# Loading all embedding ids and the dense features once at the start, with the ids kept resident in SBUF for the gathers

A Trainium2 kernel in raw Bass, reviewed for correctness before it was run.

## The reference

~~~python
import numpy as np
import jax
import jax.numpy as jnp
def _softmax(x, axis=-1):
    return jax.nn.softmax(x, axis=axis)
def _gelu(x):
    return jax.nn.gelu(x, approximate=True)
def _silu(x):
    return jax.nn.silu(x)
def _sigmoid(x):
    return jax.nn.sigmoid(x)
def _layernorm(x, axis=-1, eps=1e-05):
    m = jnp.mean(x, axis=axis, keepdims=True)
    v = jnp.var(x, axis=axis, keepdims=True)
    return (x - m) / jnp.sqrt(v + eps)
def _scatter_add(tgt, idx, src, axis=0):
    return tgt.at[idx].add(src)
def _segment_sum(src, seg, n):
    return jax.ops.segment_sum(src, seg, n)
kernel_name = 'mk_dlrm_tower_d1_rec_r8_22454a'
def setup_inputs(seed: int=0):
    np.random.seed(seed)
    _w = jnp.asarray
    def _rec_inputs():
        import jax
        import jax.numpy as jnp
        _tk = jax.random.key(seed)
        dense_ctx = jax.random.normal(jax.random.fold_in(_tk, 190), (1024, 16), jnp.float32)
        ids = jnp.stack([jax.random.randint(jax.random.fold_in(_tk, 200 + f), (1024,), 0, v, jnp.int32) for f, v in enumerate([12500, 125000, 12500, 12500, 1000, 1250, 1250, 1250, 125000, 1250, 1250, 1250, 1000, 1000, 12500, 1000, 1000, 125000, 1000, 1000, 12500, 12500, 1250, 1250, 1000, 12500, 125000, 12500, 12500, 1000, 1000, 125000])], axis=1)
        tbl_0 = 0.05 * jax.random.normal(jax.random.fold_in(_tk, 500 + 0), (12500, 16), jnp.float32)
        tbl_1 = 0.05 * jax.random.normal(jax.random.fold_in(_tk, 500 + 1), (125000, 16), jnp.float32)
        tbl_2 = 0.05 * jax.random.normal(jax.random.fold_in(_tk, 500 + 2), (12500, 16), jnp.float32)
        tbl_3 = 0.05 * jax.random.normal(jax.random.fold_in(_tk, 500 + 3), (12500, 16), jnp.float32)
        tbl_4 = 0.05 * jax.random.normal(jax.random.fold_in(_tk, 500 + 4), (1000, 16), jnp.float32)
        tbl_5 = 0.05 * jax.random.normal(jax.random.fold_in(_tk, 500 + 5), (1250, 16), jnp.float32)
        tbl_6 = 0.05 * jax.random.normal(jax.random.fold_in(_tk, 500 + 6), (1250, 16), jnp.float32)
        tbl_7 = 0.05 * jax.random.normal(jax.random.fold_in(_tk, 500 + 7), (1250, 16), jnp.float32)
        tbl_8 = 0.05 * jax.random.normal(jax.random.fold_in(_tk, 500 + 8), (125000, 16), jnp.float32)
        tbl_9 = 0.05 * jax.random.normal(jax.random.fold_in(_tk, 500 + 9), (1250, 16), jnp.float32)
        tbl_10 = 0.05 * jax.random.normal(jax.random.fold_in(_tk, 500 + 10), (1250, 16), jnp.float32)
        tbl_11 = 0.05 * jax.random.normal(jax.random.fold_in(_tk, 500 + 11), (1250, 16), jnp.float32)
        tbl_12 = 0.05 * jax.random.normal(jax.random.fold_in(_tk, 500 + 12), (1000, 16), jnp.float32)
        tbl_13 = 0.05 * jax.random.normal(jax.random.fold_in(_tk, 500 + 13), (1000, 16), jnp.float32)
        tbl_14 = 0.05 * jax.random.normal(jax.random.fold_in(_tk, 500 + 14), (12500, 16), jnp.float32)
        tbl_15 = 0.05 * jax.random.normal(jax.random.fold_in(_tk, 500 + 15), (1000, 16), jnp.float32)
        tbl_16 = 0.05 * jax.random.normal(jax.random.fold_in(_tk, 500 + 16), (1000, 16), jnp.float32)
        tbl_17 = 0.05 * jax.random.normal(jax.random.fold_in(_tk, 500 + 17), (125000, 16), jnp.float32)
        tbl_18 = 0.05 * jax.random.normal(jax.random.fold_in(_tk, 500 + 18), (1000, 16), jnp.float32)
        tbl_19 = 0.05 * jax.random.normal(jax.random.fold_in(_tk, 500 + 19), (1000, 16), jnp.float32)
        tbl_20 = 0.05 * jax.random.normal(jax.random.fold_in(_tk, 500 + 20), (12500, 16), jnp.float32)
        tbl_21 = 0.05 * jax.random.normal(jax.random.fold_in(_tk, 500 + 21), (12500, 16), jnp.float32)
        tbl_22 = 0.05 * jax.random.normal(jax.random.fold_in(_tk, 500 + 22), (1250, 16), jnp.float32)
        tbl_23 = 0.05 * jax.random.normal(jax.random.fold_in(_tk, 500 + 23), (1250, 16), jnp.float32)
        tbl_24 = 0.05 * jax.random.normal(jax.random.fold_in(_tk, 500 + 24), (1000, 16), jnp.float32)
        tbl_25 = 0.05 * jax.random.normal(jax.random.fold_in(_tk, 500 + 25), (12500, 16), jnp.float32)
        tbl_26 = 0.05 * jax.random.normal(jax.random.fold_in(_tk, 500 + 26), (125000, 16), jnp.float32)
        tbl_27 = 0.05 * jax.random.normal(jax.random.fold_in(_tk, 500 + 27), (12500, 16), jnp.float32)
        tbl_28 = 0.05 * jax.random.normal(jax.random.fold_in(_tk, 500 + 28), (12500, 16), jnp.float32)
        tbl_29 = 0.05 * jax.random.normal(jax.random.fold_in(_tk, 500 + 29), (1000, 16), jnp.float32)
        tbl_30 = 0.05 * jax.random.normal(jax.random.fold_in(_tk, 500 + 30), (1000, 16), jnp.float32)
        tbl_31 = 0.05 * jax.random.normal(jax.random.fold_in(_tk, 500 + 31), (125000, 16), jnp.float32)
        _rk = jax.random.fold_in(_tk, 7)
        W_top1 = 0.0693375 * jax.random.normal(jax.random.fold_in(_tk, 801), (208, 512), jnp.float32)
        W_top2 = 0.0441942 * jax.random.normal(jax.random.fold_in(_tk, 802), (512, 256), jnp.float32)
        W_top3 = 0.0625 * jax.random.normal(jax.random.fold_in(_tk, 803), (256, 1), jnp.float32)
        b_top1 = jnp.zeros((512,), jnp.float32)
        b_top2 = jnp.zeros((256,), jnp.float32)
        return (dense_ctx, ids, tbl_0, tbl_1, tbl_2, tbl_3, tbl_4, tbl_5, tbl_6, tbl_7, tbl_8, tbl_9, tbl_10, tbl_11, tbl_12, tbl_13, tbl_14, tbl_15, tbl_16, tbl_17, tbl_18, tbl_19, tbl_20, tbl_21, tbl_22, tbl_23, tbl_24, tbl_25, tbl_26, tbl_27, tbl_28, tbl_29, tbl_30, tbl_31, W_top1, b_top1, W_top2, b_top2, W_top3)
    dense_ctx, ids, tbl_0, tbl_1, tbl_2, tbl_3, tbl_4, tbl_5, tbl_6, tbl_7, tbl_8, tbl_9, tbl_10, tbl_11, tbl_12, tbl_13, tbl_14, tbl_15, tbl_16, tbl_17, tbl_18, tbl_19, tbl_20, tbl_21, tbl_22, tbl_23, tbl_24, tbl_25, tbl_26, tbl_27, tbl_28, tbl_29, tbl_30, tbl_31, W_top1, b_top1, W_top2, b_top2, W_top3 = _rec_inputs()
    def _L0_rec_setup():
        import jax, jax.numpy as jnp
        import numpy as np
        B, M, D = (2048, 32, 16)
        LAYERS = [64, 64, 64]
        key = jax.random.key(seed)
        ks = jax.random.split(key, 4)
        inp = {'embeddings': jax.random.normal(ks[0], (B, M, D), dtype=jnp.float32)}
        hk_1 = M
        for i, hk in enumerate(LAYERS):
            scale = (2.0 / (M * hk_1 + hk)) ** 0.5
            inp[f'W{i}'] = jax.random.normal(ks[i + 1], (M, hk_1, hk), dtype=jnp.float32) * scale
            hk_1 = hk
        return inp
    _L0_rec_all = _L0_rec_setup()
    _L0_rec_in = {k: v for k, v in _L0_rec_all.items() if k in ('W0', 'W1', 'W2')}
    del _L0_rec_all
    return {'dense_ctx': dense_ctx, 'ids': ids, 'tbl_0': tbl_0, 'tbl_1': tbl_1, 'tbl_2': tbl_2, 'tbl_3': tbl_3, 'tbl_4': tbl_4, 'tbl_5': tbl_5, 'tbl_6': tbl_6, 'tbl_7': tbl_7, 'tbl_8': tbl_8, 'tbl_9': tbl_9, 'tbl_10': tbl_10, 'tbl_11': tbl_11, 'tbl_12': tbl_12, 'tbl_13': tbl_13, 'tbl_14': tbl_14, 'tbl_15': tbl_15, 'tbl_16': tbl_16, 'tbl_17': tbl_17, 'tbl_18': tbl_18, 'tbl_19': tbl_19, 'tbl_20': tbl_20, 'tbl_21': tbl_21, 'tbl_22': tbl_22, 'tbl_23': tbl_23, 'tbl_24': tbl_24, 'tbl_25': tbl_25, 'tbl_26': tbl_26, 'tbl_27': tbl_27, 'tbl_28': tbl_28, 'tbl_29': tbl_29, 'tbl_30': tbl_30, 'tbl_31': tbl_31, 'W_top1': W_top1, 'b_top1': b_top1, 'W_top2': W_top2, 'b_top2': b_top2, 'W_top3': W_top3, 'L0_rec_W0': _L0_rec_in['W0'], 'L0_rec_W1': _L0_rec_in['W1'], 'L0_rec_W2': _L0_rec_in['W2']}
def reference(dense_ctx, ids, tbl_0, tbl_1, tbl_2, tbl_3, tbl_4, tbl_5, tbl_6, tbl_7, tbl_8, tbl_9, tbl_10, tbl_11, tbl_12, tbl_13, tbl_14, tbl_15, tbl_16, tbl_17, tbl_18, tbl_19, tbl_20, tbl_21, tbl_22, tbl_23, tbl_24, tbl_25, tbl_26, tbl_27, tbl_28, tbl_29, tbl_30, tbl_31, W_top1, b_top1, W_top2, b_top2, W_top3, L0_rec_W0, L0_rec_W1, L0_rec_W2):
    import jax
    import jax.numpy as jnp
    def _L0_rec_ref(embeddings, W0, W1, W2):
        import jax, jax.numpy as jnp
        import numpy as np
        B, M, D = (2048, 32, 16)
        LAYERS = [64, 64, 64]
        x0 = embeddings
        xk = x0
        outs = []
        for W in (W0, W1, W2):
            xk = jax.nn.relu(jnp.einsum('bmd,bhd,mhk->bkd', x0, xk, W))
            outs.append(jnp.sum(xk, axis=2))
        return jnp.concatenate(outs, axis=1)
    e = jnp.stack([tbl_0[ids[:, 0]], tbl_1[ids[:, 1]], tbl_2[ids[:, 2]], tbl_3[ids[:, 3]], tbl_4[ids[:, 4]], tbl_5[ids[:, 5]], tbl_6[ids[:, 6]], tbl_7[ids[:, 7]], tbl_8[ids[:, 8]], tbl_9[ids[:, 9]], tbl_10[ids[:, 10]], tbl_11[ids[:, 11]], tbl_12[ids[:, 12]], tbl_13[ids[:, 13]], tbl_14[ids[:, 14]], tbl_15[ids[:, 15]], tbl_16[ids[:, 16]], tbl_17[ids[:, 17]], tbl_18[ids[:, 18]], tbl_19[ids[:, 19]], tbl_20[ids[:, 20]], tbl_21[ids[:, 21]], tbl_22[ids[:, 22]], tbl_23[ids[:, 23]], tbl_24[ids[:, 24]], tbl_25[ids[:, 25]], tbl_26[ids[:, 26]], tbl_27[ids[:, 27]], tbl_28[ids[:, 28]], tbl_29[ids[:, 29]], tbl_30[ids[:, 30]], tbl_31[ids[:, 31]]], axis=1)
    z = _L0_rec_ref(e, L0_rec_W0, L0_rec_W1, L0_rec_W2)
    z = z.reshape(z.shape[0], -1)
    h = jnp.concatenate([z, dense_ctx], axis=1)
    h = jnp.maximum(h @ W_top1 + b_top1, 0.0)
    h = jnp.maximum(h @ W_top2 + b_top2, 0.0)
    y = h @ W_top3
    return y
_drawn_inputs = setup_inputs
def setup_inputs(seed=0):
    import zlib
    import numpy as np
    out = dict(_drawn_inputs(seed))
    spreads = {'b_top1': (0.0, 2.0), 'b_top2': (0.0, 0.8)}
    factors = {'tbl_0': 8.0,
     'tbl_1': 8.0,
     'tbl_2': 8.0,
     'tbl_3': 8.0,
     'tbl_4': 8.0,
     'tbl_5': 8.0,
     'tbl_6': 8.0,
     'tbl_7': 8.0,
     'tbl_8': 8.0,
     'tbl_9': 8.0,
     'tbl_10': 8.0,
     'tbl_11': 8.0,
     'tbl_12': 8.0,
     'tbl_13': 8.0,
     'tbl_14': 8.0,
     'tbl_15': 8.0,
     'tbl_16': 8.0,
     'tbl_17': 8.0,
     'tbl_18': 8.0,
     'tbl_19': 8.0,
     'tbl_20': 8.0,
     'tbl_21': 8.0,
     'tbl_22': 8.0,
     'tbl_23': 8.0,
     'tbl_24': 8.0,
     'tbl_25': 8.0,
     'tbl_26': 8.0,
     'tbl_27': 8.0,
     'tbl_28': 8.0,
     'tbl_29': 8.0,
     'tbl_30': 8.0,
     'tbl_31': 8.0,
     'L0_rec_W0': 3.465,
     'L0_rec_W1': 8.0,
     'L0_rec_W2': 8.0,
     'dense_ctx': 7.3}
    for name, (base, spread) in spreads.items():
        noise = np.random.default_rng([zlib.crc32(name.encode()), seed]).standard_normal(out[name].shape)
        drawn = base * np.exp(spread * noise) if base else spread * noise
        out[name] = jnp.asarray(drawn.astype(out[name].dtype))
    for name, factor in factors.items():
        out[name] = (out[name] * factor).astype(out[name].dtype)
    return out
~~~

## The kernel before

This version passed the check below.

~~~python
from contextlib import ExitStack
import concourse.bass as bass
from concourse import mybir
F32 = mybir.dt.float32
I32 = mybir.dt.int32
ALU = mybir.AluOpType
ACT = mybir.ActivationFunctionType
AX_X = mybir.AxisListType.X
P = 128
BATCH = 1024
FIELDS = 32
DIM = 16
HK = 64
LAYERS = 3
TILES = BATCH // P
PAIRS = 2 * TILES
D_CHUNK = 4
CHUNK = D_CHUNK * P
WIDE = 2 * CHUNK
ROWS = FIELDS * DIM
STEPS = FIELDS // 2
Q = P // FIELDS
SHIFT_TILES = 4
WRAP = Q * SHIFT_TILES
ROW_TILES = ROWS // P
POOL_STEPS = {(0, 1): (4, 9, 14), (0, 2): (5, 10, 14), (1, 1): (4, 9, 14), (1, 2): (3, 6, 9, 12, 15)}
POOL_STEPS_FIRST = {(0, 1): (), (0, 2): (), (1, 1): (7, 15), (1, 2): (5, 11)}
PHASES = tuple(POOL_STEPS)
DVE_RING, POOL_RING = 5, 2
GATHERED_AFTER = {(0, 1): (4, 4, 4), (0, 2): (2, 3, 3), (1, 1): (4, 4, 4), (1, 2): (0, 0, 0, 0, 0)}
L0_EARLY = {10: (0,), 12: (1,)}
L0_LATE = (2, 3)
BLOCK = 4
FIRST_STEP = {1: 0, 2: 2 * BLOCK}
H1, H2 = 512, 256
HALF = 512
REST = HK + DIM
MLP_LOADS = 16 * 6
def pool_steps(it, h, layer):
    first = isinstance(it, int) and it == 0
    return (POOL_STEPS_FIRST if first else POOL_STEPS)[h, layer]
def dve_steps(it, h, layer):
    return tuple(t for t in range(STEPS) if t not in pool_steps(it, h, layer))
def in_tile(steps, it, h, layer):
    return sum(len(steps(it, *phase)) for phase in PHASES[:PHASES.index((h, layer))])
def made_before(steps, it, h, layer):
    whole = [sum(len(steps(i, *phase)) for phase in PHASES) for i in (0, 1)]
    if isinstance(it, int) and it == 0:
        return in_tile(steps, it, h, layer)
    return whole[1] * (it - 1) + (whole[0] + in_tile(steps, it, h, layer))
assert sum(map(sum, GATHERED_AFTER.values())) == FIELDS
for _ring, _steps in ((DVE_RING, dve_steps), (POOL_RING, pool_steps)):
    assert all(sum(len(_steps(i, *phase)) for phase in PHASES) % _ring == 0 for i in (0, 1))
def cin_tower(nc, dense_ctx, ids, tables, w_top1, b_top1, w_top2, b_top2, w_top3,
              w0_ab, w0_ba, w0_diag, w1, w2, ident, out):
    with ExitStack() as ctx:
        def sb(name, shape, dt=F32):
            return ctx.enter_context(nc.sbuf_tensor(name, shape, dt))
        def psum(name, shape):
            return ctx.enter_context(nc.psum_tensor(name, shape, F32))
        def sem(name):
            return ctx.enter_context(nc.semaphore(name))
        x0_rows = nc.dram_tensor("x0_rows", (TILES * (FIELDS + WRAP), DIM * P), F32, kind="Internal").ap()
        x0_wide = sb("x0_wide", [P, 6, BLOCK * WIDE])
        dve_ring = sb("dve_ring", [P, DVE_RING, WIDE])
        pool_ring = sb("pool_ring", [P, POOL_RING, WIDE])
        l0_ring = sb("l0_ring", [P, SHIFT_TILES, WIDE])
        gathered = sb("gathered", [P, ROWS])
        x0_t = sb("x0_t", [P, ROW_TILES, P])
        x0_rot = sb("x0_rot", [P, WIDE])
        x0_shift = sb("x0_shift", [P, SHIFT_TILES, WIDE])
        squares = sb("squares", [FIELDS, WIDE])
        x_sb = [sb(f"x_sb{l}", [P, WIDE]) for l in range(2)]
        layer_out = sb("layer_out", [P, LAYERS, 2, CHUNK])
        z_half = sb("z_half", [P, P])
        z_low = sb("z_low", [HK, P])
        features = sb("features", [P, 2, BATCH])
        w0_sb = sb("w0_sb", [P, SHIFT_TILES, HK])
        w0d_sb = sb("w0d_sb", [FIELDS, HK])
        w_sb = [sb(f"w_sb{l}", [P, STEPS, HK]) for l in (1, 2)]
        ident_sb = sb("ident_sb", [P, P])
        idx = sb("idx", [P, FIELDS], I32)
        dense = sb("dense", [P, TILES, DIM])
        acc = [psum(f"acc{i}", [P, CHUNK]) for i in range(2)]
        x_ps = [psum(f"x_ps{l}", [P, WIDE]) for l in range(2)]
        x0_rot_ps = psum("x0_rot_ps", [P, WIDE])
        gathered1 = pool_ring[:, 0, 0:ROWS]
        w0b_sb = pool_ring[:, 1, 0:SHIFT_TILES * HK].rearrange("p (t k) -> p t k", k=HK)
        free0 = x0_wide[:, 0:2, :].rearrange("p a n -> p (a n)")
        free1 = x0_wide[:, 2:4, :].rearrange("p a n -> p (a n)")
        taken = [0]
        def mlp(n, rows=P):
            taken[0] += n
            return free0[0:rows, taken[0] - n:taken[0]]
        wt1 = mlp(2 * H1).rearrange("p (c j) -> p c j", c=2)
        wt2 = mlp(H1 // P * H2).rearrange("p (c j) -> p c j", j=H2)
        wt3 = mlp(H2 // P)
        b1 = mlp(H1 // P)
        b2 = mlp(H2 // P)
        y_sb = mlp(BATCH, 1)
        h1 = free1[:, 0:H1 // P * BATCH].rearrange("p (c n) -> p c n", n=BATCH)
        h2 = free1[:, H1 // P * BATCH:(H1 + H2) // P * BATCH].rearrange("p (c n) -> p c n", n=BATCH)
        weights = sem("weights")
        weights_b = sem("weights_b")
        w0_added = sem("w0_added")
        idx_loaded = sem("idx_loaded")
        first_gathered = [sem(f"first_gathered{j}") for j in range(ROW_TILES)]
        rows_gathered = sem("rows_gathered")
        turned_made = sem("turned_made")
        x0_t_made = sem("x0_t_made")
        x0_staged = sem("x0_staged")
        rot_loaded = sem("rot_loaded")
        shift_loaded = sem("shift_loaded")
        rot_ps_made = sem("rot_ps_made")
        squares_made = sem("squares_made")
        x0_loaded = [sem(f"x0_loaded{i}") for i in range(6)]
        l0_made = sem("l0_made")
        l0_used = sem("l0_used")
        dve_made = sem("dve_made")
        dve_used = sem("dve_used")
        pool_made = sem("pool_made")
        pool_used = sem("pool_used")
        layer_done = [sem(f"layer_done{l}") for l in range(LAYERS)]
        x_ps_made = [sem(f"x_ps_made{l}") for l in range(2)]
        x_sb_made = [sem(f"x_sb_made{l}") for l in range(2)]
        layer_out_made = sem("layer_out_made")
        z_half_made = sem("z_half_made")
        z_low_made = sem("z_low_made")
        z_made = sem("z_made")
        dense_loaded = sem("dense_loaded")
        mlp_loaded = sem("mlp_loaded")
        dense_turned = sem("dense_turned")
        dense_made = sem("dense_made")
        mlp_done = sem("mlp_done")
        h1_made = sem("h1_made")
        h2_made = sem("h2_made")
        y_made = sem("y_made")
        y_written = sem("y_written")
        def out_count(layer, p):
            if layer == 0:
                return 1 if isinstance(p, int) and p == 0 else 3 * p
            if isinstance(p, int) and p == PAIRS - 1:
                return 3 * p + (2 if layer == 1 else 3)
            return 3 * p + (2 if layer == 1 else 4)
        def block_slot(h, block):
            return 2 * h + block if block < 2 else 2 + block
        def block_loads(it, h, block):
            return 32 * (it + 1) if block < 2 else 32 * (2 * it + h + 1)
        def staged(tile):
            first = 16 * (ROW_TILES + WRAP * DIM // P)
            return first + 32 * tile
        def rows_of(tile):
            return x0_rows[bass.ts(tile, FIELDS + WRAP), :]
        def turned(j):
            first = j % 2 * CHUNK + j // 2 * P
            return x0_rot_ps[:, first:first + P]
        def step_at(layer, t):
            return (FIRST_STEP[layer] + t) % STEPS
        def x0_step(h, layer, t):
            t = step_at(layer, t)
            return x0_wide[:, block_slot(h, t // BLOCK), (t % BLOCK) * WIDE:(t % BLOCK + 1) * WIDE]
        def iterations(eng, body):
            body(0)
            with eng.Fori(1, TILES - 2) as it:
                body(it)
            body(TILES - 2)
            body(TILES - 1)
        def there(it, ahead):
            return not isinstance(it, int) or it + ahead < TILES
        block = ctx.enter_context(nc.Block())
        @block.sync
        def _(sp):
            def load_idx(tile):
                sp.dma_start(idx[:], ids[bass.ts(tile, P), :]).then_inc(idx_loaded, 16)
            def stage(tile, parts):
                rows = rows_of(tile).rearrange("f (d b) -> (f d) b", b=P).rearrange("(j p) b -> p j b", p=P)
                for first, src in ((0, parts), (ROW_TILES, [j for j in parts if j < WRAP * DIM // P])):
                    if src:
                        dst = rows[:, first + src[0]:first + src[-1] + 1, :]
                        sp.dma_start(dst, x0_t[:, src[0]:src[-1] + 1, :]).then_inc(x0_staged, 16)
            def load_block(tile, h, blk):
                slot = block_slot(h, blk)
                rows = rows_of(tile)[2 * BLOCK * blk:2 * BLOCK * (blk + 1), h * WIDE:(h + 1) * WIDE]
                rows = rows.rearrange("(t a) n -> a t n", a=2)
                for a in range(2):
                    dst = x0_wide[a * HK:(a + 1) * HK, slot, :].rearrange("p (t n) -> p t n", n=WIDE)
                    src = rows[a].unsqueeze(0).broadcast_to([HK, BLOCK, WIDE])
                    sp.dma_start(dst, src).then_inc(x0_loaded[slot], 16)
            def load_rot(tile, h):
                for q in range(Q):
                    rows = rows_of(tile)[q:q + FIELDS, h * WIDE:(h + 1) * WIDE]
                    sp.dma_start(x0_rot[q * FIELDS:(q + 1) * FIELDS, :], rows).then_inc(rot_loaded, 16)
            def load_shift(tile, h):
                for q in range(Q):
                    rows = rows_of(tile)[Q:, h * WIDE:(h + 1) * WIDE]
                    row = rows.ap[0][0]
                    src = bass.AP(rows.tensor, rows.offset, [[row, FIELDS], [Q * row, SHIFT_TILES], list(rows.ap[1])])
                    sp.dma_start(x0_shift[q * FIELDS:(q + 1) * FIELDS, :, :], src).then_inc(shift_loaded, 16)
            def block_read(it, h, blk):
                last = (BLOCK * blk - FIRST_STEP[2]) % STEPS + BLOCK
                def through(steps):
                    return made_before(steps, it, h, 2) + sum(t < last for t in steps(it, h, 2))
                sp.wait_ge(dve_made, through(dve_steps))
                sp.nop(nofuse=True)
                if not isinstance(it, int) or through(pool_steps) > 0:
                    sp.wait_ge(pool_made, through(pool_steps))
            def load_operands(tile, h, p):
                if h == 0:
                    sp.wait_ge(x0_staged, staged(tile))
                    sp.nop(nofuse=True)
                sp.wait_ge(squares_made, p + 2)
                sp.nop(nofuse=True)
                load_rot(tile, h)
                sp.wait_ge(l0_made, SHIFT_TILES * (p + 2))
                sp.nop(nofuse=True)
                load_shift(tile, h)
            load_idx(0)
            sp.dma_start(dense[:], dense_ctx.rearrange("(t p) f -> p t f", p=P)).then_inc(dense_loaded, 16)
            sp.dma_start(ident_sb[:], ident).then_inc(weights, 16)
            sp.dma_start(w0_sb[:], w0_ab).then_inc(weights, 16)
            sp.dma_start(w0d_sb[:], w0_diag).then_inc(weights, 16)
            sp.dma_start(w_sb[0][:], w1.rearrange("m h k -> (m h) k").rearrange("(t p) k -> p t k", p=P)).then_inc(weights, 16)
            sp.dma_start(w_sb[1][:], w2.rearrange("m h k -> (m h) k").rearrange("(t p) k -> p t k", p=P)).then_inc(weights, 16)
            sp.dma_start(w0b_sb[:], w0_ba).then_inc(weights_b, 16)
            for j in range(ROW_TILES):
                sp.wait_ge(x0_t_made, j + 1)
                stage(0, [j])
                sp.wait_ge(x0_staged, 16 * (j + 1 + min(j + 1, WRAP * DIM // P)))
                if j < ROW_TILES - 1:
                    load_block(0, 0, j)
            load_idx(1)
            load_rot(0, 0)
            load_shift(0, 0)
            load_block(0, 0, ROW_TILES - 1)
            sp.wait_ge(squares_made, 1)
            load_rot(0, 1)
            sp.wait_ge(l0_made, SHIFT_TILES)
            load_shift(0, 1)
            load_block(0, 1, 0)
            load_block(0, 1, 1)
            sp.wait_ge(rows_gathered, 16 * FIELDS)
            load_idx(2)
            def body(it):
                for h in range(2):
                    p = 2 * it + h
                    start = h == 0 and isinstance(it, int) and it == 0
                    if h == 0 and not start and there(it, 2):
                        sp.wait_ge(rows_gathered, 16 * FIELDS * (it + 1))
                        load_idx(it + 2)
                    if not start and there(it, 1):
                        load_operands(it + 1, h, p)
                    for blk in (2, 3):
                        if h == 0 or there(it, 1):
                            block_read(it, h, blk)
                            load_block(it + h, 1 - h, blk)
                        if blk == 2 and (start or h == 1 and there(it, 2)):
                            sp.wait_ge(x0_t_made, ROW_TILES + it + h + 1)
                            stage(it + h + 1, list(range(ROW_TILES)))
                    if start:
                        load_operands(it + 1, h, p)
                    if there(it, 1):
                        for blk in (0, 1):
                            block_read(it, h, blk)
                            load_block(it + 1, h, blk)
            iterations(sp, body)
            block_read(TILES - 1, 0, 1)
            sp.dma_start(wt1[:, 0, :], w_top1[0:P, :]).then_inc(mlp_loaded, 16)
            sp.dma_start(wt1[0:REST, 1, :], w_top1[P:, :]).then_inc(mlp_loaded, 16)
            sp.dma_start(wt2, w_top2.rearrange("(c p) j -> p c j", p=P)).then_inc(mlp_loaded, 16)
            sp.dma_start(wt3, w_top3).then_inc(mlp_loaded, 16)
            sp.dma_start(b1, b_top1).then_inc(mlp_loaded, 16)
            sp.dma_start(b2, b_top2).then_inc(mlp_loaded, 16)
            sp.wait_ge(y_made, BATCH // HALF)
            sp.dma_start(out.rearrange("n a -> a n"), y_sb).then_inc(y_written, 16)
            sp.wait_ge(y_written, 16)
        @block.gpsimd
        def _(pool):
            def gather(fields, into=gathered, first=False):
                for f in fields:
                    pool.indirect_dma_start(
                        into[:, f * DIM:(f + 1) * DIM], None, tables[f],
                        bass.IndirectOffsetOnAxis(ap=idx[:, f:f + 1], axis=0)).then_inc(
                            first_gathered[f * DIM // P] if first else rows_gathered, 16)
            def phase(it, h, layer):
                p = 2 * it + h
                first = isinstance(it, int) and it == 0
                field = sum(sum(GATHERED_AFTER[phase]) for phase in PHASES[:PHASES.index((h, layer))])
                for i, t in enumerate(pool_steps(it, h, layer)):
                    n = made_before(pool_steps, it, h, layer) + i
                    if i == 0:
                        pool.wait_ge(x_sb_made[layer - 1], 4 * p + 4)
                    if first and i == 0:
                        pool.wait_ge(turned_made, 2 * ROW_TILES)
                    if layer == 1:
                        pool.wait_ge(x0_loaded[block_slot(h, t // BLOCK)], block_loads(it, h, t // BLOCK))
                    if not isinstance(n, int) or n >= POOL_RING:
                        pool.wait_ge(pool_used, n - POOL_RING + 1)
                    slot = (in_tile(pool_steps, it, h, layer) + i) % POOL_RING
                    nc.gpsimd.tensor_tensor(pool_ring[:, slot, :], x0_step(h, layer, t), x_sb[layer - 1][:],
                                            ALU.mult).then_inc(pool_made, 1)
                    if not first and there(it, 2):
                        if field == 0:
                            pool.wait_ge(idx_loaded, 16 * (it + 3))
                            pool.wait_ge(turned_made, ROW_TILES * (it + 2))
                            pool.nop(nofuse=True)
                        gather(range(field, field + GATHERED_AFTER[h, layer][i]))
                        field += GATHERED_AFTER[h, layer][i]
            pool.wait_ge(idx_loaded, 16)
            gather(range(FIELDS), first=True)
            pool.wait_ge(idx_loaded, 32)
            pool.wait_ge(w0_added, Q)
            gather(range(FIELDS), into=gathered1)
            pool.wait_ge(idx_loaded, 48)
            pool.wait_ge(turned_made, ROW_TILES)
            gather(range(FIELDS))
            def body(it):
                for h, layer in PHASES:
                    phase(it, h, layer)
            iterations(pool, body)
        @block.scalar
        def _(act):
            def take_turned(tile):
                act.wait_ge(turned_made, ROW_TILES * (tile + 1))
                act.wait_ge(x0_staged, staged(tile - 1))
                rows = x0_rot_ps[:].rearrange("p (k s b) -> p s k b", k=2, b=P)[:, 0:ROW_TILES // 2]
                nc.scalar.copy(x0_t[:].rearrange("p (s k) b -> p s k b", k=2), rows).then_inc(x0_t_made, 1)
            def take_x0(p):
                act.wait_ge(rot_loaded, 16 * Q * (p + 1))
                if not isinstance(p, int) or p > 0:
                    act.wait_ge(l0_made, SHIFT_TILES * p)
                    act.wait_ge(layer_done[0], p)
                nc.scalar.copy(x0_rot_ps[:], x0_rot[:]).then_inc(rot_ps_made, 1)
                nc.scalar.activation(squares[:], x0_rot[0:FIELDS, :], ACT.Square).then_inc(squares_made, 1)
            def finish(layer, p, h, tile):
                a = acc[h]
                act.wait_ge(layer_done[layer], p + 1)
                if layer < 2:
                    for c in range(2):
                        for half in range(2):
                            nc.scalar.activation(x_ps[layer][half * HK:(half + 1) * HK, c * CHUNK:(c + 1) * CHUNK],
                                                 a[c * HK:(c + 1) * HK, :], ACT.Relu).then_inc(x_ps_made[layer], 1)
                if not isinstance(tile, int) or tile > 0:
                    act.wait_ge(z_half_made, LAYERS * (tile - 1) + (layer + 1))
                nc.scalar.activation(layer_out[:, layer, h, :], a[:], ACT.Relu).then_inc(layer_out_made, 1)
                if layer < 2:
                    act.wait_ge(layer_out_made, out_count(layer, p))
                    for c in range(2):
                        for half in range(2):
                            nc.scalar.copy(x_sb[layer][half * HK:(half + 1) * HK, c * CHUNK:(c + 1) * CHUNK],
                                           layer_out[c * HK:(c + 1) * HK, layer, h, :]).then_inc(x_sb_made[layer], 1)
            def lower(layer, tile):
                act.wait_ge(z_half_made, LAYERS * tile + (layer + 1))
                if not isinstance(tile, int) or tile + layer > 0:
                    act.wait_ge(z_made, LAYERS * tile + layer)
                nc.scalar.copy(z_low[:], z_half[HK:P, :]).then_inc(z_low_made, 1)
            act.wait_ge(dense_turned, 1)
            for c in range(2):
                nc.scalar.copy(features[HK:REST, 1, c * CHUNK:(c + 1) * CHUNK],
                               x0_rot_ps[0:DIM, c * CHUNK:(c + 1) * CHUNK]).then_inc(dense_made, 1)
            for j in range(ROW_TILES):
                act.wait_ge(turned_made, j + 1)
                nc.scalar.copy(x0_t[:, j, :], turned(j)).then_inc(x0_t_made, 1)
            take_x0(0)
            finish(0, 0, 0, 0)
            def body(it):
                for h in range(2):
                    p = 2 * it + h
                    if h == 0 or there(it, 1):
                        take_x0(p + 1)
                    finish(1, p, h, it)
                    if h == 1:
                        lower(0, it)
                    elif not (isinstance(it, int) and it == 0):
                        lower(2, it - 1)
                    if h == 0:
                        finish(0, p + 1, 1, it)
                    elif there(it, 1):
                        finish(0, p + 1, 0, it + 1)
                    if h == 1 and there(it, 2) or h == 0 and isinstance(it, int) and it == 0:
                        take_turned(it + h + 1)
                    if h == 1:
                        lower(1, it)
                    finish(2, p, h, it)
            iterations(act, body)
            lower(2, TILES - 1)
            done = 0
            for width, bias, dst, made in ((H1, b1, h1, h1_made), (H2, b2, h2, h2_made)):
                for n in range(BATCH // HALF):
                    for j in range(width // P):
                        bank = x_ps[done % 4 // 2][:, done % 2 * CHUNK:(done % 2 + 1) * CHUNK]
                        done += 1
                        act.wait_ge(mlp_done, done)
                        nc.scalar.activation(dst[:, j, n * HALF:(n + 1) * HALF], bank, ACT.Relu,
                                             bias=bias[:, j:j + 1]).then_inc(made, 1)
            for n in range(BATCH // HALF):
                done += 1
                act.wait_ge(mlp_done, done)
                nc.scalar.copy(y_sb[:, n * HALF:(n + 1) * HALF], acc[n][32 * n:32 * n + 1, :]).then_inc(y_made, 1)
        @block.vector
        def _(dve):
            def products(it, h, layer, between):
                p = 2 * it + h
                steps = dve_steps(it, h, layer)
                for i, t in enumerate(steps):
                    n = made_before(dve_steps, it, h, layer) + i
                    if i == 0:
                        dve.wait_ge(x_ps_made[layer - 1], 4 * p + 4)
                    if layer == 1 and (i == 0 or t // BLOCK > steps[i - 1] // BLOCK):
                        dve.wait_ge(x0_loaded[block_slot(h, t // BLOCK)], block_loads(it, h, t // BLOCK))
                    if not isinstance(n, int) or n >= DVE_RING:
                        dve.wait_ge(dve_used, n - DVE_RING + 1)
                    slot = (in_tile(dve_steps, it, h, layer) + i) % DVE_RING
                    nc.vector.tensor_tensor(dve_ring[:, slot, :], x0_step(h, layer, t), x_ps[layer - 1][:],
                                            ALU.mult).then_inc(dve_made, 1)
                    if i + 1 in between:
                        between[i + 1]()
            def sum_over_d(layer, tile):
                dve.wait_ge(layer_out_made, out_count(layer, 2 * tile + 1))
                if not isinstance(tile, int) or tile + layer > 0:
                    dve.wait_ge(z_low_made, LAYERS * tile + layer)
                    dve.wait_ge(z_made, LAYERS * tile + layer)
                nc.vector.tensor_reduce(z_half[:],
                                        layer_out[:, layer].rearrange("p h (d b) -> p b (h d)", b=P),
                                        AX_X, ALU.add).then_inc(z_half_made, 1)
            def join_chunks(layer, tile):
                rows = slice(HK, P) if layer == 1 else slice(0, HK)
                dve.wait_ge(z_low_made, LAYERS * tile + (layer + 1))
                nc.vector.tensor_tensor(features[rows, layer // 2, bass.ts(tile, P)], z_half[0:HK, :],
                                        z_low[:], ALU.add).then_inc(z_made, 1)
            def l0_products(p, tiles):
                for t in tiles:
                    if t == 0:
                        dve.wait_ge(rot_ps_made, p + 1)
                        dve.wait_ge(shift_loaded, 16 * Q * (p + 1))
                    if not isinstance(p, int) or p > 0:
                        dve.wait_ge(l0_used, SHIFT_TILES * (p - 1) + (t + 1))
                    nc.vector.tensor_tensor(l0_ring[:, t, :], x0_shift[:, t, :], x0_rot_ps[:],
                                            ALU.mult).then_inc(l0_made, 1)
            dve.wait_ge(weights, 80)
            dve.wait_ge(weights_b, 16)
            nc.vector.tensor_tensor(w0_sb[:, 0:SHIFT_TILES - 1, :], w0_sb[:, 0:SHIFT_TILES - 1, :],
                                    w0b_sb[:, 0:SHIFT_TILES - 1, :], ALU.add).then_inc(w0_added, 1)
            for q in range(1, Q):
                rows = slice(q * FIELDS, (q + 1) * FIELDS)
                nc.vector.tensor_tensor(w0_sb[rows, SHIFT_TILES - 1, :], w0_sb[rows, SHIFT_TILES - 1, :],
                                        w0b_sb[rows, SHIFT_TILES - 1, :], ALU.add).then_inc(w0_added, 1)
            l0_products(0, range(SHIFT_TILES))
            def body(it):
                first = isinstance(it, int) and it == 0
                for h in range(2):
                    p = 2 * it + h
                    ahead = h == 0 or there(it, 1)
                    products(it, h, 1, {i: lambda tiles=tiles: l0_products(p + 1, tiles)
                                        for i, tiles in L0_EARLY.items()} if ahead else {})
                    if h == 1:
                        sum_over_d(0, it)
                    elif not first:
                        sum_over_d(2, it - 1)
                    if ahead:
                        l0_products(p + 1, L0_LATE)
                    if h == 1:
                        products(it, h, 2, {3: lambda: join_chunks(0, it), 6: lambda: sum_over_d(1, it),
                                            10: lambda: join_chunks(1, it)})
                    else:
                        products(it, h, 2, {} if first else {3: lambda: join_chunks(2, it - 1)})
            iterations(dve, body)
            sum_over_d(2, TILES - 1)
            join_chunks(2, TILES - 1)
        @block.tensor
        def _(pe):
            def turn(j, rows=gathered):
                nc.tensor.transpose(turned(j), rows[:, j * P:(j + 1) * P],
                                    ident_sb[:]).then_inc(turned_made, 1)
            def turn_tile(tile, p):
                pe.wait_ge(rows_gathered, 16 * FIELDS * tile)
                pe.wait_ge(l0_made, SHIFT_TILES * (p + 2))
                for j in range(ROW_TILES):
                    turn(j, gathered1 if isinstance(tile, int) and tile == 1 else gathered)
            def layer0(p, h):
                if not isinstance(p, int) or p > 1:
                    pe.wait_ge(layer_out_made, 3 * p - 2)
                for t in range(SHIFT_TILES):
                    pe.wait_ge(l0_made, SHIFT_TILES * p + t + 1)
                    for c in range(2):
                        last = nc.tensor.matmul(acc[h][c * HK:(c + 1) * HK, :], w0_sb[:, t, :],
                                                l0_ring[:, t, c * CHUNK:(c + 1) * CHUNK], start=(t == 0), stop=False)
                    last.then_inc(l0_used, 1)
                pe.wait_ge(squares_made, p + 1)
                for c in range(2):
                    last = nc.tensor.matmul(acc[h][c * HK:(c + 1) * HK, :], w0d_sb[:],
                                            squares[:, c * CHUNK:(c + 1) * CHUNK], start=False, stop=True)
                last.then_inc(layer_done[0], 1)
            def contract(it, h, layer, between):
                p = 2 * it + h
                pe.wait_ge(layer_out_made, out_count(layer - 1, p))
                i_dve = i_pool = 0
                for t in range(STEPS):
                    if t in pool_steps(it, h, layer):
                        pe.wait_ge(pool_made, made_before(pool_steps, it, h, layer) + i_pool + 1)
                        tile = pool_ring[:, (in_tile(pool_steps, it, h, layer) + i_pool) % POOL_RING, :]
                        used = pool_used
                        i_pool += 1
                    else:
                        pe.wait_ge(dve_made, made_before(dve_steps, it, h, layer) + i_dve + 1)
                        tile = dve_ring[:, (in_tile(dve_steps, it, h, layer) + i_dve) % DVE_RING, :]
                        used = dve_used
                        i_dve += 1
                    for c in range(2):
                        last = nc.tensor.matmul(acc[h][c * HK:(c + 1) * HK, :], w_sb[layer - 1][:, step_at(layer, t), :],
                                                tile[:, c * CHUNK:(c + 1) * CHUNK],
                                                start=(t == 0), stop=(t == STEPS - 1))
                    last.then_inc(used, 1)
                    if t == STEPS - 1:
                        n = (i_pool if used is pool_used else i_dve)
                        steps = pool_steps if used is pool_used else dve_steps
                        pe.wait_ge(used, made_before(steps, it, h, layer) + n)
                        pe.sem_inc(layer_done[layer], 1)
                    if t in between:
                        between[t]()
            pe.wait_ge(dense_loaded, 16)
            pe.wait_ge(weights, 80)
            for t in range(TILES):
                last = nc.tensor.matmul(x0_rot_ps[0:DIM, t * P:(t + 1) * P],
                                        dense[:, t, :], ident_sb[:], start=True, stop=True)
            last.then_inc(dense_turned, 1)
            pe.wait_ge(dense_made, 2)
            for j in range(ROW_TILES):
                pe.wait_ge(first_gathered[j], 16 * FIELDS // ROW_TILES)
                if j >= 2:
                    pe.wait_ge(x0_t_made, j - 1)
                turn(j)
            pe.wait_ge(w0_added, Q)
            layer0(0, 0)
            def body(it):
                for h in range(2):
                    p = 2 * it + h
                    ahead = h == 0 or there(it, 1)
                    contract(it, h, 1, {})
                    if ahead:
                        layer0(p + 1, 1 - h)
                    turns = h == 1 and there(it, 2) or h == 0 and isinstance(it, int) and it == 0
                    contract(it, h, 2, {3: lambda: turn_tile(it + h + 1, p)} if turns else {})
            iterations(pe, body)
            pe.wait_ge(mlp_loaded, MLP_LOADS)
            done = 0
            for n in range(BATCH // HALF):
                cols = slice(n * HALF, (n + 1) * HALF)
                pe.wait_ge(z_made, LAYERS * HALF // P * (n + 1))
                for j in range(H1 // P):
                    out_cols = slice(j * P, (j + 1) * P)
                    bank = x_ps[done % 4 // 2][:, done % 2 * CHUNK:(done % 2 + 1) * CHUNK]
                    if done >= 4:
                        pe.wait_ge(h1_made, done - 3)
                    nc.tensor.matmul(bank, wt1[:, 0, out_cols], features[:, 0, cols], start=True, stop=False)
                    nc.tensor.matmul(bank, wt1[0:REST, 1, out_cols], features[0:REST, 1, cols],
                                     start=False, stop=True).then_inc(mlp_done, 1)
                    done += 1
            for n in range(BATCH // HALF):
                cols = slice(n * HALF, (n + 1) * HALF)
                pe.wait_ge(h1_made, H1 // P * (n + 1) if n else 8 - 4)
                for j in range(H2 // P):
                    bank = x_ps[done % 4 // 2][:, done % 2 * CHUNK:(done % 2 + 1) * CHUNK]
                    if done - 3 <= 8:
                        pe.wait_ge(h1_made, done - 3)
                    for c in range(H1 // P):
                        last = nc.tensor.matmul(bank, wt2[:, c, j * P:(j + 1) * P], h1[:, c, cols],
                                                start=(c == 0), stop=(c == H1 // P - 1))
                    last.then_inc(mlp_done, 1)
                    done += 1
            pe.wait_ge(h2_made, H2 // P * BATCH // HALF)
            for c in range(H2 // P):
                for n in range(BATCH // HALF):
                    last = nc.tensor.matmul(acc[n][32 * n:32 * n + 1, :], wt3[:, c:c + 1],
                                            h2[:, c, n * HALF:(n + 1) * HALF],
                                            start=(c == 0), stop=(c == H2 // P - 1))
                    if c == H2 // P - 1:
                        last.then_inc(mlp_done, 1)
def kernel(**inputs):
    import numpy as np
    import concourse.bacc as bacc
    from concourse.bass_utils import run_bass_kernel_spmd
    w0 = np.asarray(inputs["L0_rec_W0"])
    q, m, t = np.meshgrid(np.arange(Q), np.arange(FIELDS), np.arange(SHIFT_TILES), indexing="ij")
    a = ((m + q) % FIELDS).reshape(P, SHIFT_TILES)
    b = ((m + Q * (t + 1)) % FIELDS).reshape(P, SHIFT_TILES)
    arrays = {"w0_ab": w0[a, b], "w0_ba": w0[b, a], "w0_diag": w0[np.arange(FIELDS), np.arange(FIELDS)],
              "ident": np.eye(P, dtype=np.float32)}
    for name in ("b_top1", "b_top2", "W_top3"):
        arrays[name] = np.asarray(inputs[name]).reshape(-1, P).T
    for name in ["dense_ctx", "ids", "W_top1", "W_top2", "L0_rec_W1", "L0_rec_W2"] + \
            [f"tbl_{f}" for f in range(FIELDS)]:
        arrays[name] = np.asarray(inputs[name])
    nc = bacc.Bacc("TRN2", target_bir_lowering=False, num_devices=1)
    ap, feed = {}, {}
    for name, value in arrays.items():
        feed[f"in_{name}"] = np.ascontiguousarray(value)
        ap[name] = nc.dram_tensor(f"in_{name}", value.shape, mybir.dt.from_np(value.dtype), kind="ExternalInput").ap()
    out = nc.dram_tensor("out_y", (BATCH, 1), F32, kind="ExternalOutput").ap()
    cin_tower(nc, ap["dense_ctx"], ap["ids"], [ap[f"tbl_{f}"] for f in range(FIELDS)], ap["W_top1"], ap["b_top1"],
              ap["W_top2"], ap["b_top2"], ap["W_top3"], ap["w0_ab"], ap["w0_ba"], ap["w0_diag"],
              ap["L0_rec_W1"], ap["L0_rec_W2"], ap["ident"], out)
    result = run_bass_kernel_spmd(nc, [feed], core_ids=[0])
    return result.results[0]["out_y"]
~~~

## The change

The change replaces the per-tile id loads on the sync queue with one DMA that brings the ids of all eight tiles into `idx` as [P, TILES, FIELDS]. The three prologue gathers read slots 0, 1 and 2 directly. In the steady loop Pool copies the ids of tile `it + 2` into slot 0, so that the indirect DMAs keep a fixed offset address. To pay for the larger `idx`, `dense` moves into an unused part of `pool_ring` slot 1, and the sync engine loses its id waits.

~~~diff
--- before.py
+++ after.py
@@ -78,15 +78,15 @@
         w0_sb = sb("w0_sb", [P, SHIFT_TILES, HK])
         w0d_sb = sb("w0d_sb", [FIELDS, HK])
         w_sb = [sb(f"w_sb{l}", [P, STEPS, HK]) for l in (1, 2)]
         ident_sb = sb("ident_sb", [P, P])
-        idx = sb("idx", [P, FIELDS], I32)
-        dense = sb("dense", [P, TILES, DIM])
+        idx = sb("idx", [P, TILES, FIELDS], I32)
         acc = [psum(f"acc{i}", [P, CHUNK]) for i in range(2)]
         x_ps = [psum(f"x_ps{l}", [P, WIDE]) for l in range(2)]
         x0_rot_ps = psum("x0_rot_ps", [P, WIDE])
         gathered1 = pool_ring[:, 0, 0:ROWS]
         w0b_sb = pool_ring[:, 1, 0:SHIFT_TILES * HK].rearrange("p (t k) -> p t k", k=HK)
+        dense = pool_ring[:, 1, CHUNK:CHUNK + TILES * DIM].rearrange("p (t f) -> p t f", f=DIM)
         free0 = x0_wide[:, 0:2, :].rearrange("p a n -> p (a n)")
         free1 = x0_wide[:, 2:4, :].rearrange("p a n -> p (a n)")
         taken = [0]
         def mlp(n, rows=P):
@@ -103,8 +103,9 @@
         weights = sem("weights")
         weights_b = sem("weights_b")
         w0_added = sem("w0_added")
         idx_loaded = sem("idx_loaded")
+        idx_moved = sem("idx_moved")
         first_gathered = [sem(f"first_gathered{j}") for j in range(ROW_TILES)]
         rows_gathered = sem("rows_gathered")
         turned_made = sem("turned_made")
         x0_t_made = sem("x0_t_made")
@@ -169,10 +170,8 @@
             return not isinstance(it, int) or it + ahead < TILES
         block = ctx.enter_context(nc.Block())
         @block.sync
         def _(sp):
-            def load_idx(tile):
-                sp.dma_start(idx[:], ids[bass.ts(tile, P), :]).then_inc(idx_loaded, 16)
             def stage(tile, parts):
                 rows = rows_of(tile).rearrange("f (d b) -> (f d) b", b=P).rearrange("(j p) b -> p j b", p=P)
                 for first, src in ((0, parts), (ROW_TILES, [j for j in parts if j < WRAP * DIM // P])):
                     if src:
@@ -213,10 +212,10 @@
                 load_rot(tile, h)
                 sp.wait_ge(l0_made, SHIFT_TILES * (p + 2))
                 sp.nop(nofuse=True)
                 load_shift(tile, h)
-            load_idx(0)
-            sp.dma_start(dense[:], dense_ctx.rearrange("(t p) f -> p t f", p=P)).then_inc(dense_loaded, 16)
+            sp.dma_start(idx[:], ids.rearrange("(t p) f -> p t f", p=P)).then_inc(idx_loaded, 16)
+            sp.dma_start(dense, dense_ctx.rearrange("(t p) f -> p t f", p=P)).then_inc(dense_loaded, 16)
             sp.dma_start(ident_sb[:], ident).then_inc(weights, 16)
             sp.dma_start(w0_sb[:], w0_ab).then_inc(weights, 16)
             sp.dma_start(w0d_sb[:], w0_diag).then_inc(weights, 16)
             sp.dma_start(w_sb[0][:], w1.rearrange("m h k -> (m h) k").rearrange("(t p) k -> p t k", p=P)).then_inc(weights, 16)
@@ -227,9 +226,8 @@
                 stage(0, [j])
                 sp.wait_ge(x0_staged, 16 * (j + 1 + min(j + 1, WRAP * DIM // P)))
                 if j < ROW_TILES - 1:
                     load_block(0, 0, j)
-            load_idx(1)
             load_rot(0, 0)
             load_shift(0, 0)
             load_block(0, 0, ROW_TILES - 1)
             sp.wait_ge(squares_made, 1)
@@ -237,17 +235,12 @@
             sp.wait_ge(l0_made, SHIFT_TILES)
             load_shift(0, 1)
             load_block(0, 1, 0)
             load_block(0, 1, 1)
-            sp.wait_ge(rows_gathered, 16 * FIELDS)
-            load_idx(2)
             def body(it):
                 for h in range(2):
                     p = 2 * it + h
                     start = h == 0 and isinstance(it, int) and it == 0
-                    if h == 0 and not start and there(it, 2):
-                        sp.wait_ge(rows_gathered, 16 * FIELDS * (it + 1))
-                        load_idx(it + 2)
                     if not start and there(it, 1):
                         load_operands(it + 1, h, p)
                     for blk in (2, 3):
                         if h == 0 or there(it, 1):
@@ -274,13 +267,13 @@
             sp.dma_start(out.rearrange("n a -> a n"), y_sb).then_inc(y_written, 16)
             sp.wait_ge(y_written, 16)
         @block.gpsimd
         def _(pool):
-            def gather(fields, into=gathered, first=False):
+            def gather(slot, fields, into=gathered, first=False):
                 for f in fields:
                     pool.indirect_dma_start(
                         into[:, f * DIM:(f + 1) * DIM], None, tables[f],
-                        bass.IndirectOffsetOnAxis(ap=idx[:, f:f + 1], axis=0)).then_inc(
+                        bass.IndirectOffsetOnAxis(ap=idx[:, slot, f:f + 1], axis=0)).then_inc(
                             first_gathered[f * DIM // P] if first else rows_gathered, 16)
             def phase(it, h, layer):
                 p = 2 * it + h
                 first = isinstance(it, int) and it == 0
@@ -299,21 +292,21 @@
                     nc.gpsimd.tensor_tensor(pool_ring[:, slot, :], x0_step(h, layer, t), x_sb[layer - 1][:],
                                             ALU.mult).then_inc(pool_made, 1)
                     if not first and there(it, 2):
                         if field == 0:
-                            pool.wait_ge(idx_loaded, 16 * (it + 3))
+                            pool.wait_ge(rows_gathered, 16 * FIELDS * (it + 1))
+                            nc.gpsimd.tensor_copy(idx[:, 0, :], idx[:, bass.ds(it + 2, 1), :]).then_inc(idx_moved, 1)
+                            pool.wait_ge(idx_moved, it)
                             pool.wait_ge(turned_made, ROW_TILES * (it + 2))
                             pool.nop(nofuse=True)
-                        gather(range(field, field + GATHERED_AFTER[h, layer][i]))
+                        gather(0, range(field, field + GATHERED_AFTER[h, layer][i]))
                         field += GATHERED_AFTER[h, layer][i]
             pool.wait_ge(idx_loaded, 16)
-            gather(range(FIELDS), first=True)
-            pool.wait_ge(idx_loaded, 32)
+            gather(0, range(FIELDS), first=True)
             pool.wait_ge(w0_added, Q)
-            gather(range(FIELDS), into=gathered1)
-            pool.wait_ge(idx_loaded, 48)
+            gather(1, range(FIELDS), into=gathered1)
             pool.wait_ge(turned_made, ROW_TILES)
-            gather(range(FIELDS))
+            gather(2, range(FIELDS))
             def body(it):
                 for h, layer in PHASES:
                     phase(it, h, layer)
             iterations(pool, body)
~~~

## The check

The check is the build for the chip, then a run in the instruction-level simulator with its race detector on. The run must end, and the outputs must be finite and agree with the reference within bounds. The ways it can end:

A. it passes
B. a data race: two accesses to the same memory (SBUF, PSUM or DRAM) that nothing orders, a PSUM bank conflict among them
C. a semaphore race: a wait that different increments can meet, or an increment or clear that is not ordered with a wait and can change what the wait sees
D. deadlock or hang: instructions wait on each other for ever, whether the build finds the cycle, the simulator stops, or the run times out
E. NaN or inf turns up in an output or on the way
F. wrong values: finite, but they differ from the reference by more than the check allows
G. a read of memory that was never written or still holds another tile's data, or an access out of bounds
H. the build refuses the kernel: no space, an operand or instruction that the hardware rules do not allow, or a check of the builder such as low-precision accumulation
I. the chip stops the program with an error

## The review, before the run

**Least trusted: `rows_gathered` across the two prologue gathers.** Each gather adds 32 × 16 = 512 to this semaphore.

In the old version, SP ran `sp.wait_ge(rows_gathered, 16 * FIELDS)` before `load_idx(2)`, and Pool waited for `idx_loaded` 48 before gathering tile 2. Tile 2's DMAs therefore could not be issued until all of tile 1's had landed. The wait looked like protection for `idx`, but it also separated two batches of increments on one semaphore.

Now Pool runs `gather(1, range(FIELDS), into=gathered1)`, then `pool.wait_ge(turned_made, ROW_TILES)`, then `gather(2, range(FIELDS))`. The `turned_made` value 4 comes from tile 0's transposes, which wait for `first_gathered[j]`. Nothing there depends on tile 1's rows. All 64 DMAs may be in flight together.

PE's `turn_tile(1, 0)` waits for `rows_gathered` ≥ 512 and then reads `gathered1`. That count can be met by, for example, 31 complete tile-1 gathers plus 16 engine completions from tile 2. `l0_made` ≥ 8, its other wait, says nothing about these DMAs.

Sharing the Pool queue is no cure. The Trainium skill's DMA page says completion is not FIFO and that two in-flight DMAs on one semaphore can satisfy a wait early. Elsewhere the kernel respects this with separate `first_gathered` semaphores and with `weights_b` split from `weights`.

**Steady-loop counts.** At `it` = 1 Pool waits for 16·32·2 = 1024, which is everything issued so far, before the copy and tile 3's gathers. Every later trip drains the previous batch the same way. PE's wait for tile 2 at 1024 is therefore clean, and only the 512 wait is exposed.

**Slot 0 of `idx`.** Its first readers are tile 0's gathers. They finish before PE's transposes, and Pool has waited for `turned_made`. Later readers are drained by the `rows_gathered` wait before each copy. `idx_moved` rises once per trip for `it` = 1..5, and `wait_ge(idx_moved, it)` matches. `field == 0` holds only at the first step of phase (0, 1). Source slots run 3..7, in bounds. `idx_loaded` has a single load and a wait of 16.

**`gathered`.** The `turned_made` wait of 4·(it + 2) still covers the previous tile's transposes.

**`dense` in `pool_ring` slot 1.** It occupies columns 512..639 and `w0b_sb` occupies 0..255, so they are disjoint. `gathered1` is in slot 0. PE reads `dense` before any turn, and Pool's first ring write waits for `turned_made` 8. This is safe.

**Space.** The SBUF tensors sum to about 212,736 bytes per partition against about 212,800 usable, under 100 bytes spare. The net growth is 384 bytes. It is tight but appears to fit.

**Build.** `tensor_copy` has a [P, FIELDS] output and a [P, 1, FIELDS] input with a register offset. The element counts agree, but a strict shape check could object. DVE already uses a register offset in `features`.

**Deadlock.** Pool's new `rows_gathered` wait needs only DMAs that Pool has already issued. The removed SP waits unblock nothing and block nothing.

**Numerics.** Ids are below 125,000, so even a copy through fp32 is exact. No arithmetic changes.

The unsafe 512 wait also leaves PE's read of `gathered1` unordered with the gather's write. The same fault could be reported as a data race, but its root is a threshold that two unordered batches can meet.

Chances: A 12%, B 10%, C 66%, D 1%, E 1%, F 1%, G 1%, H 7%, I 1%.

Forecast: C

## The result

The version failed with a semaphore race.

~~~text
SemaphoreRace: PE (I-2414) waits for semaphore $109 rows_gathered >= 512, which can be met by Pool (I-600) (incremented it to 16), Pool (I-603) (incremented it to 32), Pool (I-606) (incremented it to 48), Pool (I-609) (incremented it to 64), Pool (I-612) (incremented it to 80), Pool (I-615) (incremented it to 96), Pool (I-618) (incremented it to 112), Pool (I-621) (incremented it to 128), Pool (I-624) (incremented it to 144), Pool (I-627) (incremented it to 160), Pool (I-630) (incremented it to 176), Pool (I-633) (incremented it to 192), Pool (I-636) (incremented it to 208), Pool (I-639) (incremented it to 224), Pool (I-642) (incremented it to 240), Pool (I-645) (incremented it to 256), Pool (I-648) (incremented it to 272), Pool (I-651) (incremented it to 288), Pool (I-654) (incremented it to 304), Pool (I-657) (incremented it to 320), Pool (I-660) (incremented it to 336), Pool (I-663) (incremented it to 352), Pool (I-666) (incremented it to 368), Pool (I-669) (incremented it to 384), Pool (I-672) (incremented it to 400), Pool (I-675) (incremented it to 416), Pool (I-678) (incremented it to 432), Pool (I-681) (incremented it to 448), Pool (I-684) (incremented it to 464), Pool (I-687) (incremented it to 480), Pool (I-690) (incremented it to 496), Pool (I-693) (incremented it to 51 [cut]
~~~

## The repair

A later version passed the same check. Against the failing version:

~~~diff
--- before.py
+++ after.py
@@ -106,6 +106,7 @@
         idx_loaded = sem("idx_loaded")
         idx_moved = sem("idx_moved")
         first_gathered = [sem(f"first_gathered{j}") for j in range(ROW_TILES)]
+        tile1_gathered = sem("tile1_gathered")
         rows_gathered = sem("rows_gathered")
         turned_made = sem("turned_made")
         x0_t_made = sem("x0_t_made")
@@ -268,12 +269,12 @@
             sp.wait_ge(y_written, 16)
         @block.gpsimd
         def _(pool):
-            def gather(slot, fields, into=gathered, first=False):
+            def gather(slot, fields, into=gathered):
                 for f in fields:
                     pool.indirect_dma_start(
                         into[:, f * DIM:(f + 1) * DIM], None, tables[f],
                         bass.IndirectOffsetOnAxis(ap=idx[:, slot, f:f + 1], axis=0)).then_inc(
-                            first_gathered[f * DIM // P] if first else rows_gathered, 16)
+                            (first_gathered[f * DIM // P], tile1_gathered, rows_gathered)[slot], 16)
             def phase(it, h, layer):
                 p = 2 * it + h
                 first = isinstance(it, int) and it == 0
@@ -293,15 +294,15 @@
                                             ALU.mult).then_inc(pool_made, 1)
                     if not first and there(it, 2):
                         if field == 0:
-                            pool.wait_ge(rows_gathered, 16 * FIELDS * (it + 1))
-                            nc.gpsimd.tensor_copy(idx[:, 0, :], idx[:, bass.ds(it + 2, 1), :]).then_inc(idx_moved, 1)
+                            pool.wait_ge(rows_gathered, 16 * FIELDS * it)
+                            nc.gpsimd.tensor_copy(idx[:, 2:3, :], idx[:, bass.ds(it + 2, 1), :]).then_inc(idx_moved, 1)
                             pool.wait_ge(idx_moved, it)
                             pool.wait_ge(turned_made, ROW_TILES * (it + 2))
                             pool.nop(nofuse=True)
-                        gather(0, range(field, field + GATHERED_AFTER[h, layer][i]))
+                        gather(2, range(field, field + GATHERED_AFTER[h, layer][i]))
                         field += GATHERED_AFTER[h, layer][i]
             pool.wait_ge(idx_loaded, 16)
-            gather(0, range(FIELDS), first=True)
+            gather(0, range(FIELDS))
             pool.wait_ge(w0_added, Q)
             gather(1, range(FIELDS), into=gathered1)
             pool.wait_ge(turned_made, ROW_TILES)
@@ -465,10 +466,11 @@
                 nc.tensor.transpose(turned(j), rows[:, j * P:(j + 1) * P],
                                     ident_sb[:]).then_inc(turned_made, 1)
             def turn_tile(tile, p):
-                pe.wait_ge(rows_gathered, 16 * FIELDS * tile)
+                start = isinstance(tile, int) and tile == 1
+                pe.wait_ge(tile1_gathered if start else rows_gathered, 16 * FIELDS * (1 if start else tile - 1))
                 pe.wait_ge(l0_made, SHIFT_TILES * (p + 2))
                 for j in range(ROW_TILES):
-                    turn(j, gathered1 if isinstance(tile, int) and tile == 1 else gathered)
+                    turn(j, gathered1 if start else gathered)
             def layer0(p, h):
                 if not isinstance(p, int) or p > 1:
                     pe.wait_ge(layer_out_made, 3 * p - 2)
~~~

## Which parts matter

Each of these was run through the same check:

- only the part of the repair at lines 109 to 109 (from `rows_gathered = sem("rows_gathered")`) of the failing version: failed with a semaphore race, as before
- only the part of the repair at lines 296 to 297 (from `pool.wait_ge(rows_gathered, 16 * FIELDS * (it + 1))`) of the failing version: failed with a semaphore race, as before
- only the part of the repair at lines 301 to 304 (from `gather(0, range(field, field + GATHERED_AFTER[h, layer][i]))`) of the failing version: deadlocked ("DeadlockException: Deadlock detected! / simulate(): machine quiescent with 21 timeline(s) still parked — deadlock: /   core 0 I-1097: parked on SemWait { wait: SyncWait { sync_type: semaphore, id: 110, ant_name: Some("turned_made"), wait_mode: sem_ge_imm, wait_value: Some(1), wait_reg: None }, receive_overhead_ns: 8 }")
- the repair without its part at lines 271 to 271 (from `def gather(slot, fields, into=gathered, first=False):`) of the failing version: passed the check
- the repair without its part at lines 296 to 297 (from `pool.wait_ge(rows_gathered, 16 * FIELDS * (it + 1))`) of the failing version: deadlocked ("DeadlockException: Deadlock detected! / simulate(): machine quiescent with 17 timeline(s) still parked — deadlock: /   core 0 I-1209: parked on SemWait { wait: SyncWait { sync_type: semaphore, id: 131, ant_name: Some("layer_done1"), wait_mode: sem_ge_reg, wait_value: None, wait_reg: Some("Activation_tmp_1200") }, receive_overhead_ns: 8 }")
- the repair without its part at lines 468 to 471 (from `pe.wait_ge(rows_gathered, 16 * FIELDS * tile)`) of the failing version: deadlocked ("DeadlockException: Deadlock detected! / simulate(): machine quiescent with 12 timeline(s) still parked — deadlock: /   core 0 I-1181: parked on SemWait { wait: SyncWait { sync_type: semaphore, id: 111, ant_name: Some("turned_made"), wait_mode: sem_ge_imm, wait_value: Some(12), wait_reg: None }, receive_overhead_ns: 4 }")

## Why

**The fault.** Two batches of indirect DMAs add to `rows_gathered` with nothing between them that waits for the first. Pool issues `gather(1, range(FIELDS), into=gathered1)`, then `pool.wait_ge(turned_made, ROW_TILES)`, then `gather(2, range(FIELDS))`. Each batch adds 32 × 16 = 512.

The `turned_made` value of 4 comes from tile 0's transposes. Those wait on `first_gathered[j]`, so they say nothing about tile 1's rows. Up to 1024 can be pending when PE reaches `turn_tile(1, 0)` and its `pe.wait_ge(rows_gathered, 16 * FIELDS * tile)`, which is 512. Thirty-one finished DMAs of tile 1 (496) and 16 from tile 2 meet that wait with one tile-1 gather still missing.

The version before had an ordering chain through SP. SP ran `sp.wait_ge(rows_gathered, 16 * FIELDS)` before `load_idx(2)`, and Pool ran `pool.wait_ge(idx_loaded, 48)` before the tile-2 gathers. Loading all ids at once made both lines look needless and removed them.

The tool names PE's wait for `>= 512`. The increments listed before the cut, from I-600 in steps of three to I-693, are 32 in number and make exactly one batch, taken by code order to be tile 1's. The competing ones must lie in the cut text.

**What cures it.** The repair gives tile 1 its own semaphore. Three changes work together, with the steady-loop gathers and the id copy moved to slot 2:
- `sem("tile1_gathered")` together with the tuple indexed by `[slot]` in `gather`;
- PE's wait on `tile1_gathered` for tile 1, and on `rows_gathered` at `16 * FIELDS * (tile - 1)` for later tiles;
- Pool's wait lowered to `16 * FIELDS * it`.

Now 512 on `tile1_gathered` means all of tile 1. Pool drains each batch on `rows_gathered` before issuing the next, so each later threshold also has one meaning. This is a cure; it does not merely silence the check.

**What the part runs show.**
- The declaration alone, or Pool's lines 296–297 alone, still race. Neither removes the mixing.
- Lines 301–304 alone deadlock. `gather(0, range(FIELDS))` without `first=True` then adds to `rows_gathered`, so PE's `first_gathered` waits are never met. ACT stays at `turned_made` 1, as printed.
- Without 296–297, Pool at `it` = 1 waits for 1024 while only tile 2's 512 has been issued. The tile-3 gathers come later in Pool's own code, so Pool waits on itself. PE then lacks Pool's product for step 9, and ACT parks on `layer_done1`.
- Without 468–471, `turn_tile(2, p)`, which runs after step 3 of PE's layer-2 contraction at `it` = 0, `h` = 1, waits for 1024. Pool's tile-3 gathers stand behind `pool_used` ≥ 4 − 2 + 1 = 3. PE gives that only at step 5 of the same contraction. The printed `turned_made` 12 fits ACT's `take_turned(2)`.
- Without 271 the repair passes, so removing the `first` parameter from the signature has no bearing.

The last two deadlocks show that the thresholds must move with the semaphore. They do not point to separate faults. Copying ids into slot 2 instead of slot 0 follows from choosing the semaphore by slot.

**Not settled.** The tuple line was not run alone, and 296–297 mix the count with the slot. A smaller repair should be `pool.wait_ge(rows_gathered, 16 * FIELDS)` before `gather(2, range(FIELDS))`, which restores the old order at the price of the overlap (not run).

## On a chip

It could do harm. The Trainium skill's page "DMA: Bandwidth & Descriptors" says that two in-flight DMAs sharing one semaphore can satisfy a wait early, with stale data observed on trn2. By the code, PE could then transpose unfinished rows of `gathered1`, and a late row could also land on Pool's later products in `pool_ring` slot 0; how often the timing would allow this is not shown.

## The review in hindsight

The review named the fault, the wait and the letter. The deciding step was to ask what else the removed SP wait had done: it "looked like protection for `idx`, but it also separated two batches of increments on one semaphore". It then traced the replacement, `turned_made` 4, to `first_gathered[j]` and found no link to tile 1's rows. It worked the mix out as 31 gathers plus 16 engine completions. It also showed that only the 512 wait is exposed, which agrees with the wait the tool reported.

One sentence is loose. "The removed SP waits unblock nothing and block nothing" stands under deadlock, yet the review's own first point is that one of them held tile 2's gathers back.

## What to carry to other kernels

When a wait is deleted because the buffer it guarded no longer needs it, list everything else that wait ordered, including batches of increments on the semaphore it read. For each threshold on a shared DMA semaphore, add up every increment that may have been issued by that point. If the total exceeds the threshold, drain the earlier batch before the later one is issued, or give it its own semaphore. When a batch moves to another semaphore, lower by that batch every remaining threshold on the old one that counted it, or waiters may hang or be met by another batch.
